# A change to a kernel

A Trainium2 kernel in raw Bass. Each change is traced through the code before it is run; then its result is given, and at the end why.

## The reference

~~~python
import numpy as np
import jax
import jax.numpy as jnp
def _softmax(x, axis=-1):
    return jax.nn.softmax(x, axis=axis)
def _gelu(x):
    return jax.nn.gelu(x, approximate=True)
def _silu(x):
    return jax.nn.silu(x)
def _sigmoid(x):
    return jax.nn.sigmoid(x)
def _layernorm(x, axis=-1, eps=1e-05):
    m = jnp.mean(x, axis=axis, keepdims=True)
    v = jnp.var(x, axis=axis, keepdims=True)
    return (x - m) / jnp.sqrt(v + eps)
def _scatter_add(tgt, idx, src, axis=0):
    return tgt.at[idx].add(src)
def _segment_sum(src, seg, n):
    return jax.ops.segment_sum(src, seg, n)
kernel_name = 'mk_adj_resnorm_d1_adj_r2_59599d'
def setup_inputs(seed: int=0):
    np.random.seed(seed)
    _w = jnp.asarray
    def _rec_inputs():
        import jax
        import jax.numpy as jnp
        _gk = jax.random.key(seed)
        x = -0.0002928 + 1 * jax.random.normal(jax.random.fold_in(_gk, 1), (4096, 256), jnp.float32)
        _a = jax.random.bernoulli(jax.random.fold_in(_gk, 2), 0.000488281, (4096, 4096))
        adj = _a.astype(jnp.int32)
        return (x, adj)
    x, adj = _rec_inputs()
    def _L0_gnn_setup():
        import jax, jax.numpy as jnp
        import numpy as np
        EPS = 1e-08
        key = jax.random.key(seed)
        k1, k2, k3 = jax.random.split(key, 3)
        N, IN_DIM, OUT_DIM = (4096, 256, 256)
        h = jax.random.normal(k1, (N, IN_DIM), dtype=jnp.float32)
        adj = jax.random.randint(k2, (N, N), 0, 2, dtype=jnp.int32)
        W = jax.random.normal(k3, (OUT_DIM, IN_DIM), dtype=jnp.float32) * (1.0 / np.sqrt(IN_DIM))
        return {'h': h, 'adj': adj, 'W': W}
    _L0_gnn_all = _L0_gnn_setup()
    _L0_gnn_in = {k: v for k, v in _L0_gnn_all.items() if k in ('W',)}
    del _L0_gnn_all
    return {'x': x, 'adj': adj, 'L0_gnn_W': _L0_gnn_in['W']}
def reference(x, adj, L0_gnn_W):
    import jax
    import jax.numpy as jnp
    def _L0_gnn_ref(h, adj, W):
        import jax, jax.numpy as jnp
        import numpy as np
        EPS = 1e-08
        Wh = h @ W.T
        N = Wh.shape[0]
        norms = jnp.linalg.norm(Wh, axis=1, keepdims=True)
        sim = Wh @ Wh.T / (norms * norms.T + EPS)
        mask = (adj > 0) | jnp.eye(N, dtype=bool)
        sim_masked = jnp.where(mask, sim, -jnp.inf)
        alpha = jax.nn.softmax(sim_masked, axis=1)
        return alpha @ Wh
    x = _layernorm(x + _L0_gnn_ref(x, adj, L0_gnn_W), axis=-1)
    return x
_drawn_inputs = setup_inputs
def setup_inputs(seed=0):
    import zlib
    import numpy as np
    out = dict(_drawn_inputs(seed))
    spreads = {}
    factors = {}
    for name, (base, spread) in spreads.items():
        noise = np.random.default_rng([zlib.crc32(name.encode()), seed]).standard_normal(out[name].shape)
        drawn = base * np.exp(spread * noise) if base else spread * noise
        out[name] = jnp.asarray(drawn.astype(out[name].dtype))
    for name, factor in factors.items():
        out[name] = (out[name] * factor).astype(out[name].dtype)
    return out
~~~

## The kernel

This version passes the check below.

~~~python
from contextlib import ExitStack
import concourse.bass as bass
from concourse import mybir
ALU = mybir.AluOpType
ACT = mybir.ActivationFunctionType
AX = mybir.AxisListType
F32 = mybir.dt.float32
F16 = mybir.dt.float16
BF16 = mybir.dt.bfloat16
I32 = mybir.dt.int32
U32 = mybir.dt.uint32
P = 128
SIM_EPS = 1e-8
LN_EPS = 1e-5
WORDS = 256
BITS = 16
LO = 256.0
EXP_BITS = 0x7F800000
J_SHIFT = 256 * (127 + 8) - 255
K1, K2, K3 = 16, 8, 8
SLOTS = 16
EC = 3
EDGES = EC * P
INFO = 20
I_OFF, I_NORM, I_ROW, I_END = 16, 17, 18, 19
NT = 4
Q_ACT = 12
def wait(eng, s, v):
    if not isinstance(v, int) or v > 0:
        eng.wait_ge(s, v)
def gnn_layer(nc, x, adj, w, out, force_dense=False):
    N, D = x.shape
    T = N // P
    K = D // P
    NB = T // NT
    ROW = D + 2
    x_t = x.rearrange("(t p) d -> p t d", p=P)
    adj_t = adj.rearrange("(t p) j -> p t j", p=P)
    out_t = out.rearrange("(t p) d -> p t d", p=P)
    w_h = w.rearrange("(h p) d -> p h d", p=P)
    wh_rows = nc.dram_tensor("wh_rows", (N, ROW), F32, kind="Internal").ap()
    wh_rows_t = wh_rows.rearrange("(t p) d -> p t d", p=P)
    with ExitStack() as ctx:
        def sb(name, shape, dt=F32):
            return ctx.enter_context(nc.sbuf_tensor(name, shape, dt))
        def ps(name, shape, dt=F32):
            return ctx.enter_context(nc.psum_tensor(name, shape, dt))
        def sem(name):
            return ctx.enter_context(nc.semaphore(name))
        ident = sb("ident", [P, P])
        ones = sb("ones", [P, P])
        tri = sb("tri", [P, P])
        bit_w = sb("bit_w", [P, BITS, P], BF16)
        bias_rows = sb("bias_rows", [P, WORDS], BF16)
        ones_b = sb("ones_b", [P, P], BF16)
        edge_no = sb("edge_no", [P, EDGES], F16)
        edge_of = sb("edge_of", [P, EC])
        slot_no = sb("slot_no", [P, EC, SLOTS])
        row1_no = sb("row1_no", [P, P])
        iota_i = sb("iota_i", [P, EDGES], I32)
        ln_eps = sb("ln_eps", [P, 1])
        neg_half = sb("neg_half", [P, 1])
        X = sb("X", [P, T, D])
        Wh = sb("Wh", [P, T, ROW])
        nsq = sb("nsq", [P, T])
        adj_d = sb("adj_d", [P, T], I32)
        wself = sb("wself", [P, T])
        self_t = sb("self_t", [P, T])
        xs = sb("xs", [P, 2, D])
        wsb = sb("wsb", [P, K, D])
        WT = sb("WT", [P, K, D])
        xT = sb("xT", [P, 2, D])
        junk = sb("junk", [P, EC, D])
        junk_a = sb("junk_a", [P, D])
        adjb = sb("adjb", [P, NT, N], I32)
        mask = sb("mask", [P, 2, N], BF16)
        keys_left = sb("keys_left", [P, WORDS])
        KK = sb("KK", [P, NT, K1 + K2 + K3 + 8])
        key_i = sb("key_i", [P, NT, K1], I32)
        key_e = sb("key_e", [P, NT, K1], I32)
        key_p = sb("key_p", [P, NT, K1], I32)
        key_j = sb("key_j", [P, NT, K1])
        key_r = sb("key_r", [P, NT, K1])
        V = sb("V", [P, NT, K1 + K2 + K3])
        V_left = sb("V_left", [P, NT, K1 + K2 + K3])
        valid = sb("valid", [P, NT, SLOTS])
        cnt = sb("cnt", [P, NT])
        info = sb("info", [P, NT, INFO])
        ov_k = sb("ov_k", [P, NT, 4])
        ov_e = sb("ov_e", [P, NT, 2])
        ge = sb("ge", [P, EDGES], F16)
        R = sb("R", [P, 4, EDGES])
        slot_e = sb("slot_e", [P, EC])
        hit = sb("hit", [P, EC, SLOTS])
        hitj = sb("hitj", [P, EC, SLOTS])
        jf = sb("jf", [P, EC])
        J = sb("J", [P, 4, EC], U32)
        einfo = sb("einfo", [P, 4, EC, INFO])
        G = sb("G", [P, 4, EC, ROW])
        dot = sb("dot", [P, EC])
        nn = sb("nn", [P, EC])
        sim = sb("sim", [P, 2, EC])
        we = sb("we", [P, 2, EC])
        O = sb("O", [P, 2, EC, P])
        dself = sb("dself", [P, 2, P])
        rinv = sb("rinv", [P, 2])
        ysb = sb("ysb", [P, 2, D])
        z = sb("z", [P, 2, D])
        st = sb("st", [P, 6])
        mv = sb("mv", [P, 2, 2])
        lnv = sb("lnv", [P, 2])
        rstd = sb("rstd", [P, 2])
        yo = sb("yo", [P, 2, D])
        flag_f = sb("flag_f", [P, 4])
        flag = sb("flag", [P, 1], I32)
        pack_ps = [ps(f"pack_ps{i}", [P, 512]) for i in range(2)]
        a_ps = [ps(f"a_ps{i}", [P, 512]) for i in range(2)]
        out_ps = [ps(f"out_ps{i}", [P, 512]) for i in range(2)]
        info_bank = ps("info_bank", [P, 512])
        off_bank = ps("off_bank", [P, 512])
        off_ps = off_bank[:, 0:NT]
        info_ps = info_bank[:, 0:EC * INFO].rearrange("p (c f) -> p c f", c=EC)
        def A_chunk(c):
            return a_ps[c // 2][:, (c % 2) * D:(c % 2) * D + D]
        w_loaded = sem("w_loaded")
        diag_loaded = sem("diag_loaded")
        pool_c = sem("pool_c")
        const_done = sem("const_done")
        bits_done = sem("bits_done")
        x_loaded = [sem(f"x_loaded{b}") for b in range(2)]
        x_kept = sem("x_kept")
        x_turned = sem("x_turned")
        xT_ready = sem("xT_ready")
        wh_done = sem("wh_done")
        wh_sb = sem("wh_sb")
        wh_kept = sem("wh_kept")
        rows_stored = sem("rows_stored")
        w_turned = sem("w_turned")
        w_ready = sem("w_ready")
        self_s = sem("self_s")
        self_e = sem("self_e")
        adj_loaded = [sem(f"adj_loaded{b}") for b in range(NT)]
        mask_a = sem("mask_a")
        mask_v = sem("mask_v")
        packed = sem("packed")
        find_s = sem("find_s")
        batch_s = sem("batch_s")
        cnt_ready = sem("cnt_ready")
        off_done = sem("off_done")
        info_ready = sem("info_ready")
        r_s = sem("r_s")
        info_e = sem("info_e")
        a_done = sem("a_done")
        j_s = sem("j_s")
        einfo_ready = sem("einfo_ready")
        gathered = [sem(f"gathered{b}") for b in range(4)]
        dot_s = sem("dot_s")
        we_ready = sem("we_ready")
        o_ready = sem("o_ready")
        dself_ready = sem("dself_ready")
        out_done = sem("out_done")
        rinv_ready = sem("rinv_ready")
        y_ready = sem("y_ready")
        z_ready = sem("z_ready")
        bn_s = sem("bn_s")
        ln_s = sem("ln_s")
        yo_ready = sem("yo_ready")
        stored = [sem(f"stored{b}") for b in range(2)]
        flag_s = sem("flag_s")
        flag_ps = sem("flag_ps")
        flag_ready = sem("flag_ready")
        passed = {e: sem(f"passed_{e}") for e in ("dve", "pool", "act")}
        def wait_alone(eng, e, s, v):
            if not isinstance(v, int) or v > 0:
                eng.wait_ge(s, v)
                if not isinstance(v, int):
                    eng.sem_inc(passed[e], 1)
        B_OPS = 21 + 3 * NT + 1 + 2
        block = ctx.enter_context(nc.Block())
        def slots(eng, slot, drain=NT):
            for i in range(NT):
                slot(0, i)
            with eng.Fori(1, NB - 1) as n:
                for i in range(NT):
                    slot(n, i)
            for i in range(NT):
                slot(NB - 1, i)
            for i in range(drain):
                slot(NB, i)
        def stage(n, i, d):
            t = 4 * n + (i - d)
            if isinstance(n, int) and not 0 <= t < T:
                return None
            return t
        def half(n, i, d):
            return 2 * n + (i - d) // 2
        @block.sync
        def _(sp):
            sp.dma_start(wsb[:], w_h).then_inc(w_loaded, 16)
            for b in range(2):
                sp.dma_start(xs[:, b, :], x_t[:, b, :]).then_inc(x_loaded[b], 16)
            with sp.Fori(1, T // 2) as g:
                for b in range(2):
                    wait(sp, x_turned, 2 * g + b - 1)
                    wait(sp, x_kept, 2 * g + b - 1)
                    sp.dma_start(xs[:, b, :], x_t[:, bass.ds(2 * g + b, 1), :]).then_inc(x_loaded[b], 16)
            def slot(n, i):
                a = stage(n, i, -8)
                if a is not None:
                    wait(sp, mask_a, a - NT + 1)
                    wait(sp, mask_v, a - NT + 1)
                    sp.dma_start(adjb[:, i, :], adj_t[:, bass.ds(a, 1), :]).then_inc(adj_loaded[i], 16)
                t = stage(n, i, 4)
                if t is not None:
                    wait(sp, yo_ready, t + 1)
                    sp.dma_start(out_t[:, bass.ds(t, 1), :], yo[:, i % 2, :]).then_inc(stored[i % 2], 16)
            for i in range(NT):
                wait(sp, mask_a, i + 1)
                wait(sp, mask_v, i + 1)
                sp.dma_start(adjb[:, i, :], adj_t[:, NT + i, :]).then_inc(adj_loaded[i], 16)
            for i in range(NT):
                slot(0, i)
            with sp.Fori(1, NB - 2) as n:
                for i in range(NT):
                    slot(n, i)
            for i in range(NT):
                slot(NB - 2, i)
            for i in range(NT):
                slot(NB - 1, i)
            for i in range(NT):
                slot(NB, i)
            for b in range(2):
                sp.wait_ge(stored[b], 16 * (T // 2))
        @block.gpsimd
        def _(pool):
            pool.memset(ones[:], 1.0)
            pool.memset(ones_b[:], 1.0)
            pool.memset(ln_eps[:], LN_EPS)
            pool.memset(neg_half[:], -0.5)
            pool.memset(Wh[:, :, D:D + 1], 1.0)
            pool.memset(ident[:], 0.0)
            pool.memset(tri[:], 1.0)
            pool.memset(bias_rows[:], 0.0)
            pool.memset(bit_w[:], 0.0).then_inc(pool_c, 1)
            pool.wait_ge(pool_c, 1)
            pool.affine_select(out=ident[:], in_=ident[:], compare_op=ALU.not_equal, fill=1.0, base=0,
                               pattern=[[-1, P]], channel_multiplier=1).then_inc(const_done, 1)
            pool.affine_select(out=tri[:], in_=tri[:], compare_op=ALU.is_gt, fill=0.0, base=0,
                               pattern=[[1, P]], channel_multiplier=-1)
            pool.iota(iota_i[:, 0:WORDS], pattern=[[-1, WORDS]], base=WORDS - 1, channel_multiplier=0).then_inc(pool_c, 1)
            pool.wait_ge(pool_c, 2)
            pool.tensor_copy(bias_rows[0:1, :], iota_i[0:1, 0:WORDS]).then_inc(pool_c, 1)
            pool.wait_ge(pool_c, 3)
            pool.affine_select(out=bias_rows[:], in_=bias_rows[:], compare_op=ALU.not_equal, fill=float(2 ** 23),
                               base=-1, pattern=[[0, WORDS]], channel_multiplier=1).then_inc(pool_c, 1)
            pool.wait_ge(pool_c, 4)
            pool.affine_select(out=bias_rows[:], in_=bias_rows[:], compare_op=ALU.not_equal, fill=-128.0,
                               base=-2, pattern=[[0, WORDS]], channel_multiplier=1)
            pool.iota(iota_i[:], pattern=[[1, EDGES]], base=0, channel_multiplier=0).then_inc(pool_c, 1)
            pool.wait_ge(pool_c, 5)
            pool.tensor_copy(edge_no[:], iota_i[:])
            for c in range(EC):
                pool.tensor_copy(slot_no[:, c, :], iota_i[:, 0:SLOTS])
            pool.tensor_copy(row1_no[:], iota_i[:, 1:P + 1]).then_inc(pool_c, 1)
            pool.wait_ge(pool_c, 6)
            pool.iota(iota_i[:, 0:EC], pattern=[[P, EC]], base=0, channel_multiplier=1).then_inc(pool_c, 1)
            pool.wait_ge(pool_c, 7)
            pool.tensor_copy(edge_of[:], iota_i[:, 0:EC]).then_inc(pool_c, 1)
            pool.wait_ge(pool_c, 8)
            pool.iota(iota_i[:, 0:1], pattern=[[0, 1]], base=1, channel_multiplier=1).then_inc(pool_c, 1)
            pool.wait_ge(pool_c, 9)
            for j in range(NT):
                last = pool.tensor_copy(info[:, j, I_ROW:I_ROW + 1], iota_i[:, 0:1])
            last.then_inc(const_done, 1)
            with pool.Fori(0, T // 2) as g:
                for b in range(2):
                    t = 2 * g + b
                    wait_alone(pool, "pool", x_loaded[b], 16 * g + 16)
                    pool.tensor_copy(X[:, bass.ds(t, 1), :], xs[:, b, :]).then_inc(x_kept, 1)
                    wait_alone(pool, "pool", wh_kept, t + 1)
                    pool.dma_start(wh_rows_t[:, bass.ds(t, 1), :], Wh[:, bass.ds(t, 1), :]).then_inc(rows_stored, 16)
            pool.wait_ge(rows_stored, 16 * T)
            def slot(n, i):
                t = stage(n, i, 1)
                if t is not None:
                    b = (i - 1) % 4
                    wait_alone(pool, "pool", j_s, 5 * t + 5)
                    wait_alone(pool, "pool", out_done, t - 3)
                    for c in range(EC):
                        pool.indirect_dma_start(
                            out=G[:, b, c, :], out_offset=None, in_=wh_rows,
                            in_offset=bass.IndirectOffsetOnAxis(ap=J[:, b, c:c + 1], axis=0),
                            bounds_check=N - 1, oob_is_err=False).then_inc(gathered[b], 16)
                t = stage(n, i, 3)
                if t is not None:
                    b = (i - 3) % 2
                    wait_alone(pool, "pool", y_ready, t + 1)
                    wait_alone(pool, "pool", yo_ready, t - 1)
                    pool.tensor_tensor(z[:, b, :], ysb[:, b, :],
                                       X[:, bass.ds(t, 1), :].rearrange("p a d -> p (a d)"), ALU.add).then_inc(z_ready, 1)
            slots(pool, slot)
        @block.tensor
        def _(pe):
            pe.wait_ge(const_done, 1)
            pe.wait_ge(w_loaded, 16)
            for h in range(K):
                for k in range(K):
                    last = pe.transpose(info_bank[:, k * D + h * P:k * D + h * P + P], wsb[:, h, k * P:k * P + P], ident[:])
            last.then_inc(w_turned, 1)
            pe.wait_ge(w_ready, 1)
            def turn(g, b):
                wait(pe, x_loaded[b], 16 * g + 16)
                wait(pe, xT_ready, 2 * g + b - 1)
                for k in range(K):
                    last = pe.transpose(a_ps[b][:, k * P:k * P + P], xs[:, b, k * P:k * P + P], ident[:])
                last.then_inc(x_turned, 1)
            def project(g, b):
                wait(pe, xT_ready, 2 * g + b + 1)
                wait(pe, wh_kept, 2 * g + b - 1)
                for k in range(K):
                    last = pe.matmul(out_ps[b][:, 0:D], xT[:, b, k * P:k * P + P], WT[:, k, :],
                                     start=k == 0, stop=k == K - 1)
                last.then_inc(wh_done, 1)
            for b in range(2):
                turn(0, b)
            for b in range(2):
                project(0, b)
            with pe.Fori(1, T // 2) as g:
                for b in range(2):
                    turn(g, b)
                for b in range(2):
                    project(g, b)
            def pack(a, j):
                b = j % 2
                wait(pe, mask_a, a + 1)
                wait(pe, mask_v, a + 1)
                wait(pe, find_s, 3 * (a - 1))
                for q in range(BITS):
                    pe.matmul(pack_ps[b][:, 0:WORDS], bit_w[:, q, :], mask[:, b, q * WORDS:q * WORDS + WORDS],
                              start=q == 0, stop=False)
                pe.matmul(pack_ps[b][:, 0:WORDS], ones_b[:], bias_rows[:], start=False, stop=True).then_inc(packed, 1)
            def offsets(nb):
                wait(pe, cnt_ready, nb + 1)
                pe.matmul(off_ps, tri[:], cnt[:], start=True, stop=True).then_inc(off_done, 1)
            pe.wait_ge(const_done, 2)
            pe.wait_ge(bits_done, 1)
            for j in range(NT):
                pack(j, j)
            offsets(0)
            def slot(n, i):
                t = stage(n, i, 2)
                if t is not None:
                    b = i % 2
                    wait(pe, dot_s, 7 * t)
                    for c in range(EC):
                        last = pe.matmul(A_chunk(c), R[:, (i - 2) % 4, c * P:c * P + P],
                                         Wh[:, bass.ds(t, 1), 0:D], start=True, stop=True)
                    last.then_inc(a_done, 1)
                t = stage(n, i, 3)
                if t is not None:
                    b = (i - 3) % 2
                    wait(pe, o_ready, t + 1)
                    wait(pe, dself_ready, t + 1)
                    wait(pe, y_ready, t - 1)
                    for c in range(EC):
                        pe.matmul(out_ps[b][:, 0:D + 1], O[:, b, c, :], G[:, (i - 3) % 4, c, 0:D + 1],
                                  start=c == 0, stop=False)
                    pe.matmul(out_ps[b][:, 0:D + 1], dself[:, b, :], Wh[:, bass.ds(t, 1), 0:D + 1],
                              start=False, stop=True).then_inc(out_done, 1)
                t = stage(n, i, 0)
                if t is not None:
                    wait(pe, r_s, 2 * t + 2)
                    wait(pe, einfo_ready, t)
                    for c in range(EC):
                        last = pe.matmul(info_ps[:, c, :], R[:, i, c * P:c * P + P],
                                         info[:, i, :], start=True, stop=True)
                    last.then_inc(info_e, 1)
                a = stage(n, i, -4)
                if a is not None:
                    pack(a, i)
                    if i == NT - 1:
                        offsets(n + 1)
            slots(pe, slot)
            pe.wait_ge(flag_s, 5)
            pe.matmul(off_ps[:, 0:1], ones[:], flag_f[:, 3:4], start=True, stop=True).then_inc(flag_ps, 1)
        QA = Q_ACT * WORDS
        @block.scalar
        def _(act):
            act.dma_start(adj_d[:], bass.AP(tensor=adj.tensor, offset=0, ap=[[N + 1, P], [P * (N + 1), T]]), allow_slow_non_contiguous=True).then_inc(diag_loaded, 16)
            for i in range(NT):
                act.dma_start(adjb[:, i, :], adj_t[:, i, :]).then_inc(adj_loaded[i], 16)
            act.preload_act_table_set("sqrt_and_others")
            act.wait_ge(w_turned, 1)
            act.activation(WT[:], info_bank[:].rearrange("p (k d) -> p k d", k=K), ACT.Copy).then_inc(w_ready, 1)
            def keep(g, b):
                t = 2 * g + b
                wait(act, wh_done, t + 1)
                wait(act, wh_kept, t)
                act.activation(junk_a[:], out_ps[b][:, 0:D], ACT.Square, accum_out=nsq[:, bass.ds(t, 1)]).then_inc(wh_sb, 1)
                wait(act, wh_sb, t + 1)
                act.activation(Wh[:, bass.ds(t, 1), D + 1:D + 2], nsq[:, bass.ds(t, 1)], ACT.Sqrt)
                act.activation(Wh[:, bass.ds(t, 1), 0:D], out_ps[b][:, 0:D], ACT.Copy).then_inc(wh_kept, 1)
            with act.Fori(0, T // 2) as g:
                for b in range(2):
                    keep(g, b)
            act.preload_act_table_set("natural_log_exp_and_others")
            act.wait_ge(self_s, 4)
            act.activation(self_t[:], self_t[:], ACT.Exp).then_inc(self_e, 1)
            def compare(a, j):
                wait(act, adj_loaded[j], (a - j) * 4 + 16)
                wait(act, packed, a - 1)
                act.activation(mask[:, j % 2, 0:QA], adjb[:, j, 0:QA], ACT.Sign, bias=neg_half[:, 0:1]).then_inc(mask_a, 1)
            act.wait_ge(const_done, 2)
            for j in range(NT):
                compare(j, j)
            def slot(n, i):
                t = stage(n, i, 3)
                if t is not None:
                    b = (i - 3) % 2
                    wait(act, dot_s, 7 * t + 7)
                    wait(act, o_ready, t - 1)
                    act.activation(we[:, b, :], sim[:, b, :], ACT.Exp).then_inc(we_ready, 1)
                t4 = stage(n, i, 4)
                if t4 is not None:
                    b = i % 2
                    wait(act, bn_s, 2 * t4 + 2)
                    act.activation(lnv[:, b:b + 1], mv[:, b, 1:2], ACT.Ln, bias=ln_eps[:, 0:1]).then_inc(ln_s, 1)
                    wait(act, ln_s, 2 * t4 + 1)
                    act.activation(rstd[:, b:b + 1], lnv[:, b:b + 1], ACT.Exp, scale=-0.5).then_inc(ln_s, 1)
                if t is not None:
                    b = (i - 3) % 2
                    wait(act, out_done, t - 1)
                    act.activation(dself[:, b, :], ident[:], ACT.Copy, scale=wself[:, bass.ds(t, 1)]).then_inc(dself_ready, 1)
                a = stage(n, i, -4)
                if a is not None:
                    compare(a, i)
                if t is not None:
                    wait(act, rinv_ready, t + 1)
                    wait(act, z_ready, t - 1)
                    act.activation(ysb[:, b, :], out_ps[b][:, 0:D], ACT.Copy, scale=rinv[:, b:b + 1]).then_inc(y_ready, 1)
                t = stage(n, i, 0)
                if t is not None:
                    wait(act, info_e, t + 1)
                    wait(act, o_ready, t - 3)
                    act.activation(einfo[:, i, :, :], info_ps, ACT.Copy).then_inc(einfo_ready, 1)
            slots(act, slot)
        @block.vector
        def _(dve):
            dve.memset(info[:, :, 0:I_ROW], 0.0)
            dve.memset(ov_k[:], 0.0)
            dve.memset(ov_e[:], 0.0)
            dve.wait_ge(const_done, 1)
            for q in range(BITS):
                weight = float(2 ** (q + 7)) if q < Q_ACT else float(2 ** (q + 8))
                last = dve.tensor_scalar(bit_w[:, q, :], ident[:], weight, None, ALU.mult)
            last.then_inc(bits_done, 1)
            with dve.Fori(0, T // 2) as g:
                for b in range(2):
                    t = 2 * g + b
                    wait(dve, x_turned, t + 1)
                    if b == 0:
                        wait(dve, wh_done, 2 * g)
                    dve.tensor_copy(xT[:, b, :], a_ps[b][:, 0:D]).then_inc(xT_ready, 1)
            dve.wait_ge(wh_kept, T)
            norm = Wh[:, :, D + 1]
            dve.tensor_tensor(self_t[:], norm, norm, ALU.mult).then_inc(self_s, 1)
            dve.wait_ge(self_s, 1)
            dve.tensor_scalar(self_t[:], self_t[:], SIM_EPS, None, ALU.add).then_inc(self_s, 1)
            dve.wait_ge(self_s, 2)
            dve.reciprocal(self_t[:], self_t[:]).then_inc(self_s, 1)
            dve.wait_ge(self_s, 3)
            dve.tensor_tensor(self_t[:], nsq[:], self_t[:], ALU.mult).then_inc(self_s, 1)
            dve.wait_ge(diag_loaded, 16)
            dve.wait_ge(self_e, 1)
            dve.scalar_tensor_tensor(out=wself[:], in0=adj_d[:], scalar=0.0, in1=self_t[:], op0=ALU.is_le,
                                     op1=ALU.mult).then_inc(self_s, 1)
            def compare(a, j):
                wait(dve, adj_loaded[j], (a - j) * 4 + 16)
                wait(dve, packed, a - 1)
                dve.tensor_scalar(mask[:, j % 2, QA:N], adjb[:, j, QA:N], 0.0, 0.5, ALU.is_gt, ALU.subtract).then_inc(mask_v, 1)
            def find(a, j):
                wait_alone(dve, "dve", packed, a + 1)
                keys = pack_ps[j % 2][:, 0:WORDS]
                dve.max(KK[:, j, 0:8], keys).then_inc(find_s, 1)
                wait_alone(dve, "dve", find_s, 3 * a + 1)
                dve.match_replace(out=keys_left[:], in_to_replace=KK[:, j, 0:8], in_values=keys, imm_value=0.0).then_inc(find_s, 1)
                wait_alone(dve, "dve", find_s, 3 * a + 2)
                dve.max(KK[:, j, 8:16], keys_left[:]).then_inc(find_s, 1)
            def find_batch(nb):
                s0 = B_OPS * nb
                k = [0]
                def step(ins):
                    k[0] += 1
                    ins.then_inc(batch_s, 1)
                def settle(alone=False):
                    (wait_alone(dve, "dve", batch_s, s0 + k[0]) if alone else wait(dve, batch_s, s0 + k[0]))
                def level(lo, n):
                    key = KK[:, :, lo:lo + n]
                    step(dve.tensor_scalar(key_e[:, :, 0:n], key.bitcast(I32), 23, None, ALU.logical_shift_right))
                    step(dve.tensor_copy(key_i[:, :, 0:n], key))
                    step(dve.tensor_scalar(key_p[:, :, 0:n], key.bitcast(I32), EXP_BITS, None, ALU.bitwise_and))
                    settle()
                    step(dve.tensor_scalar(key_i[:, :, 0:n], key_i[:, :, 0:n], 255, None, ALU.bitwise_and))
                    step(dve.tensor_tensor(key_r[:, :, 0:n], key, key_p[:, :, 0:n].bitcast(F32), ALU.subtract))
                    settle()
                    step(dve.scalar_tensor_tensor(out=key_j[:, :, 0:n], in0=key_e[:, :, 0:n], scalar=256.0,
                                                  in1=key_i[:, :, 0:n], op0=ALU.mult, op1=ALU.subtract))
                    settle()
                    step(dve.scalar_tensor_tensor(out=V[:, :, lo:lo + n], in0=key, scalar=LO, in1=key_j[:, :, 0:n],
                                                  op0=ALU.is_ge, op1=ALU.mult))
                wait(dve, find_s, 3 * (4 * nb + 4))
                level(0, K1)
                settle(True)
                for j in range(NT):
                    last = dve.max(KK[:, j, K1:K1 + K2], key_r[:, j, 0:K1])
                step(last)
                settle()
                level(K1, K2)
                settle(True)
                for j in range(NT):
                    last = dve.max(KK[:, j, K1 + K2:K1 + K2 + K3], key_r[:, j, 0:K2])
                step(last)
                settle()
                level(K1 + K2, K3)
                settle()
                step(dve.tensor_reduce(KK[:, :, K1 + K2 + K3 + 7], key_r[:, :, 0:K3], AX.X, ALU.max))
                wait_alone(dve, "dve", info_e, 4 * nb)
                for j in range(NT):
                    last = dve.max(info[:, j, 0:8], V[:, j, :])
                step(last)
                settle(True)
                for j in range(NT):
                    last = dve.match_replace(out=V_left[:, j, :], in_to_replace=info[:, j, 0:8], in_values=V[:, j, :], imm_value=0.0)
                step(last)
                settle(True)
                for j in range(NT):
                    last = dve.max(info[:, j, 8:16], V_left[:, j, :])
                step(last)
                settle()
                step(dve.tensor_scalar(valid[:], info[:, :, 0:SLOTS], 0.0, None, ALU.is_gt))
                settle()
                if not isinstance(nb, int) or nb > 0:
                    wait(dve, off_done, nb)
                dve.tensor_reduce(cnt[:], valid[:], AX.X, ALU.add).then_inc(cnt_ready, 1)
                step(dve.tensor_tensor(ov_k[:], ov_k[:], KK[:, :, 15:40:8], ALU.max))
                step(dve.tensor_copy(info[:, :, I_NORM], Wh[:, bass.ds(4 * nb, 4), D + 1]))
                wait(dve, off_done, nb + 1)
                step(dve.tensor_copy(info[:, :, I_OFF], off_ps))
                wait(dve, cnt_ready, nb + 1)
                step(dve.tensor_tensor(info[:, :, I_END], off_ps, cnt[:], ALU.add))
                settle()
                dve.tensor_tensor(ov_e[:], ov_e[:], info[:, :, 15:20:4], ALU.max).then_inc(info_ready, 1)
                batch_count.append(k[0])
            batch_count = []
            B_OPS = 3 * 7 + 2 + 1 + 3 + 1 + 4
            for j in range(NT):
                compare(j, j)
                find(j, j)
            find_batch(0)
            assert batch_count[0] == B_OPS, batch_count
            def slot(n, i):
                t = stage(n, i, 1)
                if t is not None:
                    b = (i - 1) % 4
                    ip = einfo[:, b, :, :]
                    wait(dve, einfo_ready, t + 1)
                    wait(dve, j_s, 5 * t)
                    dve.tensor_tensor(slot_e[:], edge_of[:], ip[:, :, I_OFF], ALU.subtract).then_inc(j_s, 1)
                    wait(dve, j_s, 5 * t + 1)
                    dve.tensor_tensor(hit[:], slot_no[:], slot_e[:].rearrange("p (c o) -> p c o", o=1).to_broadcast([P, EC, SLOTS]),
                                      ALU.is_equal).then_inc(j_s, 1)
                    wait(dve, j_s, 5 * t + 2)
                    dve.tensor_tensor(hitj[:], hit[:], ip[:, :, 0:SLOTS], ALU.mult).then_inc(j_s, 1)
                    wait(dve, j_s, 5 * t + 3)
                    dve.tensor_reduce(jf[:], hitj[:], AX.X, ALU.add).then_inc(j_s, 1)
                    wait(dve, j_s, 5 * t + 4)
                    wait(dve, gathered[b], 48 * (n + (i - 1 - b) // 4))
                    dve.tensor_scalar(J[:, b, :], jf[:], float(-J_SHIFT), 0.0, ALU.add, ALU.max).then_inc(j_s, 1)
                t = stage(n, i, 3)
                if t is not None:
                    b = (i - 3) % 2
                    g = (i - 3) % 4
                    wait(dve, we_ready, t + 1)
                    wait(dve, out_done, t - 1)
                    for c in range(EC):
                        last = dve.tensor_scalar(O[:, b, c, :], row1_no[:], einfo[:, g, c, I_ROW:I_ROW + 1], we[:, b, c:c + 1],
                                                 ALU.is_equal, ALU.mult)
                    last.then_inc(o_ready, 1)
                t4 = stage(n, i, 4)
                if t4 is not None:
                    b = i % 2
                    wait(dve, ln_s, 2 * t4 + 2)
                    wait(dve, stored[b], 16 * half(n, i, 4))
                    dve.tensor_scalar(yo[:, b, :], z[:, b, :], mv[:, b, 0:1], rstd[:, b:b + 1], ALU.subtract,
                                      ALU.mult).then_inc(yo_ready, 1)
                t0 = stage(n, i, 0)
                if t0 is not None:
                    wait(dve, info_ready, n + 1)
                    wait(dve, batch_s, B_OPS * (n + 1))
                    wait(dve, r_s, 2 * t0)
                    dve.tensor_scalar(ge[:], edge_no[:], info[:, i, I_OFF:I_OFF + 1], None, ALU.is_ge).then_inc(r_s, 1)
                    wait(dve, r_s, 2 * t0 + 1)
                    wait(dve, a_done, t0 - 3)
                    dve.scalar_tensor_tensor(out=R[:, i, :], in0=edge_no[:], scalar=info[:, i, I_END:I_END + 1],
                                             in1=ge[:], op0=ALU.is_lt, op1=ALU.mult).then_inc(r_s, 1)
                a = stage(n, i, -4)
                if a is not None:
                    compare(a, i)
                    find(a, i)
                if t is not None:
                    b = (i - 3) % 2
                    wait(dve, out_done, t + 1)
                    wait(dve, y_ready, t - 1)
                    dve.reciprocal(rinv[:, b:b + 1], out_ps[b][:, D:D + 1]).then_inc(rinv_ready, 1)
                t2 = stage(n, i, 2)
                if t2 is not None:
                    b = i % 2
                    g = (i - 2) % 4
                    wait(dve, a_done, t2 + 1)
                    wait(dve, gathered[g], 48 * (n + (i - 2 - g) // 4 + 1))
                    wait(dve, einfo_ready, t2 + 1)
                    wait(dve, dot_s, 7 * t2)
                    for c in range(EC):
                        dve.tensor_tensor_reduce(junk[:, c, :], G[:, g, c, 0:D], A_chunk(c), 1.0, 0.0, ALU.mult, ALU.add,
                                                 dot[:, c:c + 1]).then_inc(dot_s, 1)
                    dve.tensor_tensor(nn[:], G[:, g, :, D + 1], einfo[:, g, :, I_NORM], ALU.mult).then_inc(dot_s, 1)
                    wait(dve, dot_s, 7 * t2 + 4)
                    dve.tensor_scalar(nn[:], nn[:], SIM_EPS, None, ALU.add).then_inc(dot_s, 1)
                    wait(dve, dot_s, 7 * t2 + 5)
                    dve.reciprocal(nn[:], nn[:]).then_inc(dot_s, 1)
                    wait(dve, dot_s, 7 * t2 + 6)
                    wait(dve, we_ready, t2 - 1)
                    dve.tensor_tensor(sim[:, b, :], dot[:], nn[:], ALU.mult).then_inc(dot_s, 1)
                if t is not None:
                    b = (i - 3) % 2
                    wait(dve, z_ready, t + 1)
                    wait(dve, bn_s, 2 * t)
                    dve.bn_stats(st[:], z[:, b, :]).then_inc(bn_s, 1)
                    wait_alone(dve, "dve", bn_s, 2 * t + 1)
                    wait_alone(dve, "dve", yo_ready, t - 1)
                    dve.bn_aggr(mv[:, b, :], st[:]).then_inc(bn_s, 1)
                if a is not None and i == NT - 1:
                    find_batch(n + 1)
            slots(dve, slot)
            dve.tensor_reduce(flag_f[:, 0:1], ov_k[:], AX.XY, ALU.max)
            dve.tensor_reduce(flag_f[:, 1:2], ov_e[:, :, 0], AX.X, ALU.max)
            dve.tensor_reduce(flag_f[:, 2:3], ov_e[:, :, 1], AX.X, ALU.max).then_inc(flag_s, 1)
            dve.wait_ge(flag_s, 1)
            dve.tensor_scalar(flag_f[:, 0:1], flag_f[:, 0:1], LO, None, ALU.is_ge).then_inc(flag_s, 1)
            dve.tensor_scalar(flag_f[:, 1:2], flag_f[:, 1:2], 0.0, None, ALU.is_gt).then_inc(flag_s, 1)
            dve.wait_ge(flag_s, 3)
            dve.scalar_tensor_tensor(out=flag_f[:, 3:4], in0=flag_f[:, 2:3], scalar=float(EDGES), in1=flag_f[:, 0:1],
                                     op0=ALU.is_gt, op1=ALU.add).then_inc(flag_s, 1)
            dve.wait_ge(flag_s, 4)
            dve.tensor_tensor(flag_f[:, 3:4], flag_f[:, 3:4], flag_f[:, 1:2], ALU.add).then_inc(flag_s, 1)
            dve.wait_ge(flag_ps, 1)
            dve.tensor_copy(flag[:], off_ps[:, 0:1]).then_inc(flag_ready, 1)
_INS = ["x", "adj", "L0_gnn_W"]
def kernel(**inputs):
    import numpy as _np
    import concourse.bacc as _bacc
    from concourse import mybir as _mybir
    from concourse.bass_utils import run_bass_kernel_spmd as _run
    nc = _bacc.Bacc("TRN2", target_bir_lowering=False, num_devices=1)
    arrays, args = {}, []
    for name in _INS:
        a = _np.ascontiguousarray(inputs[name])
        arrays[f"in_{name}"] = a
        args.append(nc.dram_tensor(f"in_{name}", a.shape, _mybir.dt.from_np(a.dtype), kind="ExternalInput").ap())
    o = nc.dram_tensor("out_0", inputs["x"].shape, _mybir.dt.float32, kind="ExternalOutput").ap()
    gnn_layer(nc, *args, o)
    r = _run(nc, [arrays], core_ids=[0])
    return r.results[0]["out_0"]
~~~

## The check

Each version is built for the chip and then run in the instruction-level simulator with its race detector on. The run must end, and the outputs must be finite and agree with the reference within bounds. A version can fail by a data race, a semaphore race, a deadlock, NaN or inf, wrong values, a read of memory that it has not written, or a refusal by the build. The simulator fills memory that was never written with NaN and refuses most reads of bytes that still belong to an earlier tile. The race detector takes semaphore waits and drains, with what follows from them, as order. Queue order serves between TensorE's matmuls and transposes, except in the row-tile case below; on another engine it does not order a compute instruction's write after an earlier compute instruction's read, whatever the distance. It also counts as data races, when nothing orders them, two engines on one PSUM bank and 32-partition quadrant, reads included; two matmuls from different row tiles of one tiling mode into one bank and quadrant; and two Pool instructions in which different Q7 cores both read or both write the same 16 partitions, the cores being counted from each operand's start partition. A wait on an engine's compute instruction covers its earlier compute instructions. Most reads of SBUF or PSUM bytes last written under another tensor's name are refused, padding included.

## Change 1, to the kernel above

~~~diff
--- before.py
+++ after.py
@@ -348,6 +348,9 @@
                 pack(j, j)
             offsets(0)
             def slot(n, i):
+                a = stage(n, i, -4)
+                if a is not None:
+                    pack(a, i)
                 t = stage(n, i, 2)
                 if t is not None:
                     b = i % 2
@@ -375,11 +378,8 @@
                         last = pe.matmul(info_ps[:, c, :], R[:, i, c * P:c * P + P],
                                          info[:, i, :], start=True, stop=True)
                     last.then_inc(info_e, 1)
-                a = stage(n, i, -4)
-                if a is not None:
-                    pack(a, i)
-                    if i == NT - 1:
-                        offsets(n + 1)
+                if stage(n, i, -4) is not None and i == NT - 1:
+                    offsets(n + 1)
             slots(pe, slot)
             pe.wait_ge(flag_s, 5)
             pe.matmul(off_ps[:, 0:1], ones[:], flag_f[:, 3:4], start=True, stop=True).then_inc(flag_ps, 1)
@@ -411,8 +411,8 @@
                 wait(act, packed, a - 1)
                 act.activation(mask[:, j % 2, 0:QA], adjb[:, j, 0:QA], ACT.Sign, bias=neg_half[:, 0:1]).then_inc(mask_a, 1)
             act.wait_ge(const_done, 2)
-            for j in range(NT):
-                compare(j, j)
+            for a in range(NT + 1):
+                compare(a, a % NT)
             def slot(n, i):
                 t = stage(n, i, 3)
                 if t is not None:
@@ -431,9 +431,9 @@
                     b = (i - 3) % 2
                     wait(act, out_done, t - 1)
                     act.activation(dself[:, b, :], ident[:], ACT.Copy, scale=wself[:, bass.ds(t, 1)]).then_inc(dself_ready, 1)
-                a = stage(n, i, -4)
+                a = stage(n, i, -5)
                 if a is not None:
-                    compare(a, i)
+                    compare(a, (i + 1) % NT)
                 if t is not None:
                     wait(act, rinv_ready, t + 1)
                     wait(act, z_ready, t - 1)
@@ -553,8 +553,9 @@
                 batch_count.append(k[0])
             batch_count = []
             B_OPS = 3 * 7 + 2 + 1 + 3 + 1 + 4
+            compare(0, 0)
             for j in range(NT):
-                compare(j, j)
+                compare(j + 1, (j + 1) % NT)
                 find(j, j)
             find_batch(0)
             assert batch_count[0] == B_OPS, batch_count
@@ -603,9 +604,11 @@
                     wait(dve, a_done, t0 - 3)
                     dve.scalar_tensor_tensor(out=R[:, i, :], in0=edge_no[:], scalar=info[:, i, I_END:I_END + 1],
                                              in1=ge[:], op0=ALU.is_lt, op1=ALU.mult).then_inc(r_s, 1)
+                a = stage(n, i, -5)
+                if a is not None:
+                    compare(a, (i + 1) % NT)
                 a = stage(n, i, -4)
                 if a is not None:
-                    compare(a, i)
                     find(a, i)
                 if t is not None:
                     b = (i - 3) % 2
~~~

### Trace

1. The hunks, in order.
   - PE `slot`: `pack(a, i)` with `a = stage(n, i, -4)` moves from the end to the top. It touches pack_ps, mask, bit_w, `packed`, `mask_a`, `mask_v` and `find_s`.
   - PE `slot` end: only `offsets(n + 1)` stays, under the same condition. It touches off_bank, cnt, `cnt_ready` and `off_done`.
   - ACT prologue: compares run for a = 0..4 instead of 0..3.
   - ACT `slot`: the stage offset goes from -4 to -5 and the buffer index from `i` to `(i + 1) % NT`. It touches adjb, mask, `adj_loaded`, `packed` and `mask_a`.
   - DVE prologue: `compare(0, 0)`, then per j `compare(j + 1, (j + 1) % NT)` and `find(j, j)`.
   - DVE `slot`: compare at offset -5 before `find` at -4. It touches mask, adjb, `adj_loaded`, `mask_v` and `packed`.

2. Constants: N = 4096, P = 128, so T = 32 and NB = T // NT = 8. `slots` runs n = 0 unrolled, `eng.Fori(1, NB - 1)`, n = 7 unrolled, then n = 8 as drain. The separate `slot(NB - 1, i)` shows the loop end is exclusive, so the loop runs n = 1..6.

3. Does the prologue get through? DVE `compare(0)` has `packed` threshold -1 and needs `adj_loaded[0]` at 16. `compare(1)` has threshold 0. `find(0)` waits for `packed` 1, which pack(0) gives after `mask_a` 1 and `mask_v` 1. `compare(2)` needs `packed` 1, and so on. `compare(4, 0)` needs `adj_loaded[0]` at (4-0)*4+16 = 32 and `packed` 3. SP issues the second load of buffer 0 once `mask_a` and `mask_v` are 1, and pack(2) needs `find_s` 3, from find(0). ACT's compare(4) has the same needs. `find(3)` needs pack(3), which needs `find_s` 6 from find(1). `find_batch(0)` then meets `offsets(0)`. The prologue completes.

4. Can the earlier pack overwrite keys still being read? `wait(pe, find_s, 3 * (a - 1))`: pack(4) writes pack_ps[0] after `find_s` 9. That counts find(0..2), and find(2) is the last reader of pack_ps[0]. Pack(5) needs 12, covering find(3) on pack_ps[1]. Both readers of the bank, `dve.max` and `match_replace`, increment within that count. Closed.

5. Is mask written while PE still reads it? Mask has two halves. Compare(a) uses `j % 2` with j = (i+1) % 4 and a = 4n+i+5, so j % 2 equals a % 2. It waits `packed` ≥ a-1, so pack(a-2), the previous reader of that half, has completed. PE's pack(a) waits both masks at a+1. Closed by those waits.

6. Is adjb refilled too early, or read before its load? SP's load of tile a waits `mask_a` and `mask_v` at a-3, so compare(a-4) on both engines is done. On the reading side, the first slot n=0, i=0 gives a = 5, j = 1: the wait is (5-1)*4+16 = 32, the second load of buffer 1. A middle trip n=3, i=3 gives a = 20, j = 0: the wait is 96, the sixth load of buffer 0 (tiles 0, 4, 8, 12, 16, 20). These match.

7. Does the steady state block itself? In slot (n, i), PE's pack(4n+i+4) needs compare(4n+i+4), which ACT and DVE ran one slot earlier, and find(4n+i+2), two slots earlier. DVE's compare(4n+i+5) needs pack(4n+i+3), from PE's previous slot. DVE's find(4n+i+4) needs the pack at the top of PE's same slot. `offsets(n + 1)` stays at the end of i = 3 and meets `find_batch(n + 1)`. No cycle appears in the middle of the run. SP loads tile b after the `yo_ready` wait for tile b-13, which is long past when compare(b) runs in the slot where t4 = b-9. No cycle there either.

8. Do the last trips stay in range? `stage` is guarded only for a Python integer: `if isinstance(n, int) and not 0 <= t < T: return None`. In the `Fori`, n is a register value, so every i runs its compare. At n = 6 the new offset gives a = 24+5 = 29, 30, 31 and, for i = 3, a = 24+8 = 32. Tile 32 does not exist. The old offset gave at most 24+3+4 = 31.

9. What does compare(32, 0) wait for? `wait(act, adj_loaded[j], (a - j) * 4 + 16)` becomes `adj_loaded[0]` ≥ 32*4+16 = 144, and DVE has the same wait. The increments of `adj_loaded[0]` come from ACT's initial load (tile 0), SP's prologue load (tile 4) and SP slots a = 4n+8 with i = 0. SP's slot n=0 gives tile 8, and `sp.Fori(1, NB - 2)` runs n = 1..5, giving 12, 16, 20, 24, 28. Its unrolled slots at n = 6 and later give a ≥ 32 and are dropped by the guard. The total is 8 loads, 128. SP peels n = 6 off its loop for its larger lead; ACT and DVE keep the `slots` bounds. 144 is never reached.

10. Does anything else release the engines? The 144 is on a semaphore only DMAs into adjb[:, 0] increment, and all eight are already counted. DVE stops before find(31); PE, with pack(31) issued, cannot pass `cnt_ready` in `offsets(7)`. ACT stops at the same slot, after its dself write and before ysb, so `y_ready` stops, Pool's z for that tile never comes, and SP's `yo_ready` and `stored` counts never complete.

11. Legality: the changed calls use the same operands, dtypes and engines; `(i + 1) % NT` is a Python integer, and the register wait has the same form as before. No new space is used. Offsets -4 and below zero elsewhere keep their old ranges.

12. Weighing: the reuse of mask, pack_ps and adjb is ordered by `packed`, `find_s` and `mask_a`/`mask_v`. The certain fault, on any schedule, is the loop's last trip n = 6, i = 3 waiting for a ninth load that no engine issues. The expected first failure is a hang on ACT and DVE.

Verdict before the run: it deadlocks (chance of passing: 3 in 100).

### Result

The version deadlocked.

~~~text
DeadlockException: Deadlock detected!
simulate(): machine quiescent with 9 timeline(s) still parked — deadlock:
  The program has branches, so an instruction said to be still to come may never run.
  Core 0: ACT is stuck at I-1420 (RegisterAlu, just before kernel.py:412): adj_loaded0 (Sem118) is 128 and must be >= 144. Everything found on this core that adds to it has run; ACT I-1156 (DMACopy, kernel.py:391) is the last in program order.
  Core 0: DVE is stuck at I-2295 (EventSemaphore, just before kernel.py:480): adj_loaded0 (Sem118) is 128 and must be >= 144. Everything found on this core that adds to it has run; ACT I-1156 (DMACopy, kernel.py:391) is the last in program order.
  Core 0: PE is stuck at I-1055 (Matmult, kernel.py:344): cnt_ready (Sem127) is 7 and must be >= 8. DVE I-2457 (TensorReduce, kernel.py:544) adds 1 on each pass of its loop, and DVE is stuck in that loop at I-2295.
  Core 0: SP is stuck at I-198 (DMACopy, kernel.py:216): yo_ready (Sem149) is 24 and must be >= 25. DVE I-1947 (TensorScalarPtr, kernel.py:595) adds 1 on each pass of its loop, and DVE is stuck in that loop at I-2295; 11 more instructions would add to it.
  Core 0: PL is stuck at I-475 (EventSemaphore, just before kernel.py:299): y_ready (Sem145) is 24 and must be >= 25. ACT I-1309 (Activation, kernel.py:440) adds 1 on each pass of its loop, and ACT is stuck in that loop at I-1420; 10 more instructions would add to it.
~~~

## Trying a fix

Steps 8 and 9 found this fault. ACT and DVE both wait for adj_loaded0 >= 144, the (32 - 0) * 4 + 16 of compare(32, 0) at n = 6, i = 3, while eight loads leave 128. Trip n = 6 must be peeled on these two engines, so that `stage` can drop tile 32.

~~~diff
--- before.py
+++ after.py
@@ -178,12 +178,13 @@
         B_OPS = 21 + 3 * NT + 1 + 2
         block = ctx.enter_context(nc.Block())
-        def slots(eng, slot, drain=NT):
+        def slots(eng, slot, drain=NT, tail=1):
             for i in range(NT):
                 slot(0, i)
-            with eng.Fori(1, NB - 1) as n:
+            with eng.Fori(1, NB - tail) as n:
                 for i in range(NT):
                     slot(n, i)
-            for i in range(NT):
-                slot(NB - 1, i)
+            for m in range(NB - tail, NB):
+                for i in range(NT):
+                    slot(m, i)
             for i in range(drain):
                 slot(NB, i)
@@ -444,5 +445,5 @@
                     wait(act, o_ready, t - 3)
                     act.activation(einfo[:, i, :, :], info_ps, ACT.Copy).then_inc(einfo_ready, 1)
-            slots(act, slot)
+            slots(act, slot, tail=2)
         @block.vector
         def _(dve):
@@ -645,5 +646,5 @@
                 if a is not None and i == NT - 1:
                     find_batch(n + 1)
-            slots(dve, slot)
+            slots(dve, slot, tail=2)
             dve.tensor_reduce(flag_f[:, 0:1], ov_k[:], AX.XY, ALU.max)
             dve.tensor_reduce(flag_f[:, 1:2], ov_e[:, :, 0], AX.X, ALU.max)
~~~

With `tail=2`, ACT and DVE loop over n = 1..5 and run n = 6 with a Python integer. There `stage(6, 3, -5)` is 32 and returns None, while tiles 29 to 31 are still compared, and `find(31)` and `find_batch(7)` remain. PE and Pool keep their bounds. The new risk is the longer unrolled code and a race in the earlier packs that the hang hid. The waits on `packed`, `find_s` and the mask counts appear to cover those reuses. Chance of passing: 90 in 100.

The patched version passed the check.

The pass confirms that peeling n = 6 on ACT and DVE ends the hang, and that the check finds no race in the earlier packs; no chip ran the patched version. The patch cures the fault and adds no wait. It keeps the one-tile lead and gives up one rolled trip on two engines. Ending the loop of `slots` at `NB - 2` for all four of its engines is another place.

## Why change 1 failed

A bound in `stage` acts only where `isinstance(n, int)` holds, so inside a `Fori` the loop's end alone keeps the tile index below `T`. Before the change the offset -4 reached tile 31 at most on the last trip. A chip would hang too: the Trainium skill on debugging hangs names unsatisfiable semaphore waits as a cause. No chip run is shown.

The trace in hindsight. The forecast before the first run was right. Steps 8 and 9 decided it, and step 10 also foresaw the secondary stalls: PE in `offsets(7)`, Pool on `y_ready` and SP on `yo_ready`. Steps 3 and 7 hold as far as liveness goes, since the engines reached the seventh block before parking and the patched version ran to its end. The patched version keeps the compares at `stage(n, i, -5)` and `pack` at the top of PE's slot, so its pass also bears out the ordering of mask, pack_ps and adjb that steps 4 to 6 read from the waits.

To carry over. When a change raises a stage's lead inside a software pipeline, recompute the largest tile index on the last trip of the runtime loop. A bounds guard that acts only on Python integers does not cover that trip.
